# A change to a kernel

A Trainium2 kernel in raw Bass. Each change is traced through the code before it is run; then its result is given, and at the end why.

## The inputs

From the reference program:

~~~python
kernel_name = 'mk_gps_d1_gnn_r8_508ab7'
~~~

The reference program's inputs, by name, type and shape:

~~~text
x: float32 [1250, 1024]
src: int32 [20000]
dst: int32 [20000]
L0_gnn_W: float32 [1024, 1024]
L0_gnn_b: float32 [1024]
L0_mix_Wq: float32 [1024, 1024]
L0_mix_bq: float32 [1024]
L0_mix_Wk: float32 [1024, 1024]
L0_mix_bk: float32 [1024]
L0_mix_Wv: float32 [1024, 1024]
L0_mix_bv: float32 [1024]
L0_mix_Wo: float32 [1024, 1024]
L0_mix_bo: float32 [1024]
L0_mix_orf: float32 [256, 64]
L0_ffn_gate_w: float32 [8, 1024]
L0_ffn_gate_b: float32 [8]
L0_ffn_expert_w: float32 [8, 1024, 1024]
L0_ffn_expert_b: float32 [8, 1024]
~~~

## The kernel

This version passes the check below. Parts that the changes do not touch are left out, as marked.

~~~python
from contextlib import ExitStack
import concourse.bass as bass
from concourse import mybir
P = 128
N, D = 1250, 1024
TT = -(-N // P)
NP = TT * P
LAST = N - (TT - 1) * P
KT = D // P
CW = 512
NC = D // CW
H, DK, M = 16, 64, 256
MH = M // P
# ... lines 14 to 16 left out
PAIRS = -(-EDGES // PAIR) + 1
MAXT = (2 * N + 2 * (P - 1)) // P + 1 + 2 * (E - 2) + 1
FAR = 4096
# ... lines 20 to 26 stand in the diff
EPS_PHI = 1e-6
QW = 256
NQ = D // QW
# ... lines 30 to 35 left out
START = 5
PHI_SCALE = float(DK) ** -0.25
SQ_SCALE = (1.0 / (2.0 * DK ** 0.5) / PHI_SCALE) ** 0.5
# ... lines 39 to 47 left out
ds = bass.ds
def gps_layer(nc, x, dst_pairs, src_cols, dst_cols, wg, bg, wq, bq, wk, bk, wv, bv, wo, bo, orf,
              gate_w, gate_b, expert_w, expert_b, out):
    x2n_half = [nc.dram_tensor(f"x2n_half{c}", [NP, CW], F32, kind="Internal").ap() for c in range(NC)]
    h_half = nc.dram_tensor("h_half", [TT, P, CW], F32, kind="Internal").ap()
    rests = nc.dram_tensor("count_rests", [TT + 1, P, NP], F32R, kind="Internal").ap()
    y1 = nc.dram_tensor("y1_scratch", [NC, TT, P, CW], F32, kind="Internal").ap()
    ctx = ExitStack()
    with ctx:
        def sem(name):
            return ctx.enter_context(nc.semaphore(name))
        def keep(name, shape, dt, where=ctx):
            return where.enter_context(nc.sbuf_tensor(name, shape, dt))
# ... lines 61 to 69 stand in the diff
        deg = keep("deg", [P, TT], F32)
        biasT = keep("biasT", [P, 3, KT], F32)
        PB = ctx.enter_context(nc.psum_tensor("PB", [P, 8 * 512], F32))
        s0 = ExitStack()
        s1 = ExitStack()
        hrf = keep("hrf", [P, 2, TT, QW], F32, s1)
        s1.close()
        hr = keep("hr", [P, 2, TT, QW], F32R, s0)
        s1 = ExitStack()
        wqh0 = keep("wqh0", [P, KT, QW], F32R, s1)
        wql0 = keep("wql0", [P, KT, QW], F32R, s1)
        iota = keep("iota", [P, NP], F16, s1)
        sc = keep("sc", [P, 2 * PAIRS], F32, s1)
        dc = keep("dc", [P, 2 * PAIRS], F32, s1)
        s1.close()
        hh = keep("hh", [P, 2, TT, QW], F32R, s0)
        s0.close()
# ... lines 87 to 90 left out
        attnT = keep("attnT", [P, KT, NP], F32, s0)
        s0.close()
        s0 = ExitStack()
        xg = keep("xg", [P, NC, CW], F32, s0)
        s1 = ExitStack()
        mwh1 = keep("mwh1", [P, KT, D], F32R, s1)
        s1.close()
        s1 = ExitStack()
# ... lines 99 to 102 left out
        s1.close()
        s0.close()
        slot0 = keep("slot0", [P, D * TT], F32)
        pa = ExitStack()
        xh = keep("xh", [P, KT, NP], F32R, pa)
        xl = keep("xl", [P, KT, NP], F32R, pa)
# ... lines 109 to 118 stand in the diff
        pb.close()
        pb = ExitStack()
        sci = keep("sci", [P, 2 * PAIRS], I32, pb)
# ... lines 122 to 134 left out
        pb.close()
        pb = ExitStack()
        ATf = keep("ATf", [P, TT, NP], F32, pb)
        pb.close()
        AT = keep("AT", [P, TT, NP], F32R, pa)
# ... lines 140 to 142 left out
        pb = ExitStack()
        wqh1 = keep("wqh1", [P, KT, QW], F32R, pb)
        wql1 = keep("wql1", [P, KT, QW], F32R, pb)
        ohs = keep("ohs", [P, 4, NP], BF16, pb)
# ... lines 147 to 149 left out
        degacc = keep("degacc", [P, NP], F32, pb)
        dscr = keep("dscr", [P, P], F32, pb)
        rngi = keep("rngi", [1, 4, TT], I32, pb)
        spill = keep("spill", [P, 2, QW], F32, pb)
        lsum = keep("lsum", [P, TT], F32, pb)
# ... lines 155 to 160 stand in the diff
        keep("hw_first", [P, 2, 2, KT, P], F32, pb)
        xrow = keep("xrow", [P, RING, QW], F32, pb)
        resty = keep("resty", [P, QW], F32, pb)
        pb.close()
        hw = keep("hw", [P, 3, 2, KT, P], F32R, pa)
        pb = ExitStack()
        bob = keep("bob", [P, D], F32, pb)
# ... lines 168 to 176 stand in the diff
        pa.close()
        last_raw = ohs[:, 0:2, :].rearrange("p a n -> p (a n)").bitcast(F32)
# ... lines 179 to 184 left out
        pa.close()
        x2 = keep("x2", [P, TT, D], F32)
        pr = ExitStack()
# ... lines 188 to 252 left out
        def bank(b, n=CW):
            return PB[:, 512 * b:512 * b + n]
# ... lines 255 to 298 left out
        class Rows:
            def __init__(self, name, chunks):
# ... lines 301 to 303 left out
                self.wready = sem(f"{name}_wready")
# ... lines 305 to 308 left out
        ro = Rows("ro", NC)
# ... lines 310 to 320 left out
        a_cst = sem("a_cst")
# ... lines 322 to 330 left out
        exp_done = sem("exp_done")
        kph_ready = sem("kph_ready")
        qph_ready = sem("qph_ready")
        kv_done = sem("kv_done")
        kv_evac = sem("kv_evac")
# ... lines 336 to 341 stand in the diff
        s_xhat = sem("s_xhat")
        x2t_done = sem("x2t_done")
# ... lines 344 to 374 left out
        def apart(eng):
            eng.sem_inc(s_apart, 1)
# ... lines 377 to 394 left out
        def graph_over(eng):
            eng.wait_ge(g_free, TILES)
            for i in range(RING):
                eng.wait_ge(g_out[i], stored(i, TILES))
        def rest_tiles(eng):
            eng.wait_ge(rest_count, 1)
            return eng.value_load(fixi[0:1, 0:1], min_val=1, max_val=TT * TT)
# ... lines 402 to 404 left out
        def block_of(i):
            return nc.s_assert_within(i, 0, TT - 1, skip_runtime_bounds_check_because="n is below TT * TT, and 205 / 2048 is a tenth for it")
# ... lines 407 to 413 stand in the diff
            sp.dma_start(sci[:, :], src_cols).then_inc(s_edges[1], 16)
            sp.dma_start(dci[:, :], dst_cols).then_inc(s_edges[2], 16)
# ... lines 416 to 424 left out
            for i in range(SPILL, TILES):
                q, t = i // TT, i % TT
                if i == DEG_AT:
                    sp.wait_ge(at_done, TT)
                    sp.dma_start(bg0, bg[:, 0:CW].rearrange("a (s n) -> a s n", n=QW).broadcast_to([P, 2, QW])).then_inc(s_bias[3], 16)
                sp.wait_ge(tile_evac, i + 1)
                sp.dma_start(h_half[t, :, (q % 2) * QW:(q % 2 + 1) * QW], spill[:, i % 2, :]).then_inc(h_stored[i % 2], 16)
            def load_weights(r, w, c):
                for k in range(KT):
                    i = KT * c + k
                    if i >= 4:
                        sp.wait_ge(r.wready, i - 3)
# ... lines 437 to 449 left out
            sp.dma_start(bob[:, :], bo.broadcast_to([P, D])).then_inc(s_bias[4], 16)
# ... lines 451 to 456 left out
            sp.dma_start(bg1[:, :, :], bg[:, CW:D].rearrange("a (s n) -> a s n", n=QW).broadcast_to([P, 2, QW])).then_inc(s_bias[3], 16)
            sp.dma_start(hraw[:, :, :], wk[0]).then_inc(a_raw, 16)
            for u in range(TILES):
# ... lines 460 to 466 left out
                if u == TT + 4:
                    sp.wait_ge(a_w, START + 1)
                    sp.dma_start(hraw[:, :, :], wv[0]).then_inc(a_raw, 16)
            sp.wait_ge(g_done, TILES)
            sp.dma_start(qf[:, 0:M], orf).then_inc(a_orf, 16)
            sp.wait_ge(a_w, START + 2)
            sp.dma_start(hraw[:, :, :], wq[0]).then_inc(a_raw, 16)
            with sp.Fori(1, KT) as j:
                for i, w in enumerate((wk, wv, wq)):
                    sp.wait_ge(a_w, START + 3 * j + i)
                    sp.dma_start(hraw[:, :, :], w[ds(j, 1)].rearrange("a p k n -> (a p) k n")).then_inc(a_raw, 16)
# ... lines 478 to 482 left out
            sp.dma_start(gb[:, :], gate_b.broadcast_to([P, E])).then_inc(s_bias[6], 16)
# ... lines 484 to 486 left out
            with sp.Fori(1, TT // 2) as g:
                for i in range(2):
                    sp.wait_ge(ro.free, 2 * g + 1 + i)
                    sp.dma_start(yrow[:, i, :], y1[0, ds(2 * g + i, 1)].rearrange("a p n -> (a p) n")).then_inc(o_y[i], 16)
# ... lines 491 to 496 left out
            def load_bias(e):
                sp.dma_start(ebb[:, :], expert_b[ds(e, 1)].broadcast_to([P, D])).then_inc(eb_ready, 16)
# ... lines 499 to 553 left out
        def _(pool):
# ... lines 555 to 589 left out
            for t in range(TT):
                pool.wait_ge(ln_a, 3 * t + 3)
                g.tensor_scalar(varx[:, t:t + 1], ssq[:, t:t + 1], 1.0 / D, EPS_LN, ALU.mult, ALU.add).then_inc(s_rstd, 1)
# ... lines 593 to 595 left out
                g.tensor_scalar(xn_tile(t), xn_tile(t), negmean[:, t:t + 1], rstd[:, t:t + 1], ALU.add,
                                ALU.mult).then_inc(s_xn, 1)
            def low_quarter(q):
                for k in range(KT):
                    i = KT * q + k
                    pool.wait_ge(w_high, i + 1)
                    g.tensor_tensor(wql[q % 2][:, k, :], raw_g[:, i % 4, :], wqh[q % 2][:, k, :].bitcast(F32),
                                    ALU.subtract).then_inc(w_ready, 1)
            def degrees(b):
                pool.wait_ge(at_evac, b + 3)
                pool.wait_ge(s_pchain, b + 1)
                g.tensor_tensor(degacc[:, :], degacc[:, :], counts(b), ALU.add).then_inc(s_pchain, 1)
                pool.wait_ge(s_pchain, b + 2)
                g.tensor_tensor(counts(b).bitcast(F32R), counts(b), AT[:, b, :].bitcast(F32), ALU.subtract).then_inc(rest_made, 1)
# ... lines 610 to 626 left out
            def split_head(j, i):
# ... lines 628 to 632 left out
                g.tensor_tensor(hw[:, i, 1], hraw[:, :, :], hw[:, i, 0].bitcast(F32), ALU.subtract).then_inc(a_w, 1)
            rest_pool = rest_tiles(pool)
            def load_rest(b, t):
                g.dma_start(restb[:, :], rests[ds(b, 1), :, ds(t * P, P)].rearrange("a p n -> (a p) n")).then_inc(rest_ready, 16)
# ... lines 637 to 639 left out
            def add_rests(q):
                with pool.Fori(0, rest_pool) as n:
                    b, t = rest_tile(n)
                    k = rest_pool * q + n
                    pool.wait_ge(rest_taken, k + START + 1)
# ... lines 645 to 647 left out
                    g.dma_start(y1[q // 2, ds(t, 1), :, (q % 2) * QW:(q % 2 + 1) * QW].rearrange("a p n -> (a p) n"), resty[:, :],
                                accum_op=ALU.add).then_inc(rest_added, 16)
# ... lines 650 to 654 left out
            for u in range(TILES):
# ... lines 656 to 659 left out
                g.tensor_tensor(xrow[:, u % RING, :], xrow[:, u % RING, :], bob[:, q * QW:(q + 1) * QW], ALU.add).then_inc(xb_ready, 1)
# ... lines 661 to 668 left out
            def split_slab(r, c, k):
# ... lines 670 to 672 left out
                g.tensor_tensor(wl[c][:, k, :], raw[:, k % 4, :], wh[c][:, k, :].bitcast(F32), ALU.subtract).then_inc(r.wready, 1)
            graph_over(pool)
            g.memset(orfn[:, :, :].bitcast(F32), -1.0).then_inc(a_cst, 1)
            g.memset(vt[:, :, :, DK:DK + 1], 1.0).then_inc(a_cst, 1)
            g.memset(tk[:, :, N:NP].bitcast(F32), 0.0).then_inc(a_cst, 1)
# ... lines 678 to 684 stand in the diff
            g.tensor_tensor(orfn[0:64, 0], qf[0:64, 0:M], orfh[0:64, :].bitcast(F32), ALU.subtract).then_inc(a_cst, 1)
            g.tensor_tensor(orfn[64:128, 1], qf[64:128, 0:M], orfh[64:128, :].bitcast(F32), ALU.subtract).then_inc(a_cst, 1)
            pool.wait_ge(a_cst, 10)
            split_head(0, 2)
# ... lines 689 to 695 stand in the diff
            attention_over(pool)
            split_weights(ro, 1)
            g.iota(iota8[:, :, :], [[0, TT], [1, E]], base=0, channel_multiplier=0,
                   allow_small_or_imprecise_dtypes=True).then_inc(s_route_const, 1)
            g.iota(thr[:, :, :], [[0, E], [P, TT]], base=P, channel_multiplier=0,
                   allow_small_or_imprecise_dtypes=True).then_inc(s_route_const, 1)
# ... lines 702 to 716 left out
            def low(k):
                pool.wait_ge(mw_high, k + 1)
                g.tensor_tensor(mwl0[:, k, :], mraw[0][:, k, :], mwh0[:, k, :].bitcast(F32),
                                ALU.subtract).then_inc(mw_ready, 1)
            for t in range(TT):
                pool.wait_ge(s_mean, t + 1)
                g.tensor_scalar(varx[:, t:t + 1], aggr[:, t, 1:2], EPS_LN, None, ALU.add).then_inc(s_rstd2, 1)
# ... lines 724 to 727 left out
            def gather_half(T, c):
                pool.wait_ge(mt_trans, START + 2 * T - 1 + c if c else START + 2 * T - 1)
                apart(pool)
                g.tensor_copy(here[:, c:c + 1], slots[:, ds(T, 1)]).then_inc(here_ready, 1)
# ... lines 732 to 742 left out
            def aim(T):
                apart(pool)
                g.tensor_copy(there[:, :], target[:, ds(T, 1)]).then_inc(there_ready, 1)
            def add_tile(T):
# ... lines 747 to 750 left out
                g.indirect_dma_start(out[:, :], bass.IndirectOffsetOnAxis(ap=there[:, 0:1], axis=0),
                                     ybuf[:, :, :].rearrange("p c n -> p (c n)"), None, bounds_check=N - 1,
                                     oob_is_err=False, compute_op=ALU.add).then_inc(y_added, 16)
# ... lines 754 to 774 left out
        def _(act):
            a = nc.scalar
            for b in range(TT):
                act.wait_ge(s_x[b], 16)
                act.wait_ge(ln_a, 3 * b)
                a.activation(junk, xn_tile(b), ACT.Identity, accum_out=sums[:, b:b + 1]).then_inc(ln_a, 1)
                act.wait_ge(ln_a, 3 * b + 1)
                a.mul(negmean[:, b:b + 1], sums[:, b:b + 1], -1.0 / D).then_inc(ln_a, 1)
# ... lines 783 to 792 left out
            def rest_squares(b):
                act.wait_ge(rest_made, b + 1)
                a.activation(PB[:, 1536 * (b % 2):1536 * (b % 2) + NP], counts(b), ACT.Square, accum_out=lsum[:, b:b + 1]).then_inc(rest_sum, 1)
# ... lines 796 to 818 left out
            for i in range(TILES):
# ... lines 820 to 830 left out
                if i < SPILL:
                    to = hrf[:, q, t, :]
                else:
                    to = spill[:, i % 2, :]
                    if i >= SPILL + 2:
                        act.wait_ge(h_stored[i % 2], 16 * ((i - SPILL) // 2))
                a.activation(to, bank(7 - i % 2, QW), ACT.Copy).then_inc(tile_evac, 1)
# ... lines 838 to 852 left out
            act.wait_ge(a_cst, 10)
            act.wait_ge(s_bias[0], 48)
            act.wait_ge(xt_low, 2 * TT)
            def project(j, i, wi):
                c0, n = THIRDS[i % 3]
                act.wait_ge(proj_done, 6 + 9 * j + 3 * wi + i % 3 + 1)
                act.wait_ge(t_done, START + 6 * j + i)
                act.wait_ge(sq_ready, START + 6 * j + i)
                apart(act)
                a.activation(qf[:, 0:n], bank(i % 3, n), ACT.Identity,
                             bias=biasT[:, wi, ds(j, 1)]).then_inc(qf_ready, 1)
                act.wait_ge(qf_ready, 3 + 6 * j + i + 1)
                act.wait_ge(phi_done, START + 22 * j + KEYS_OVER[i])
                a.activation(tk[0:64, 0, c0:c0 + n], qf[0:64, 0:n], ACT.Copy)
                a.activation(tk[64:128, 1, c0:c0 + n], qf[64:128, 0:n], ACT.Copy).then_inc(t_hi, 1)
                one, two = squares[i % 2]
                act.wait_ge(s_done, START + 6 * j + i)
                a.activation(one[64:96, 0:n], qf[0:32, 0:n], ACT.Square, scale=SQ_SCALE)
                a.activation(two[64:96, 0:n], qf[32:64, 0:n], ACT.Square, scale=SQ_SCALE)
                a.activation(one[0:32, 0:n], qf[64:96, 0:n], ACT.Square, scale=SQ_SCALE)
                a.activation(two[0:32, 0:n], qf[96:128, 0:n], ACT.Square, scale=SQ_SCALE).then_inc(sq_ready, 1)
# ... lines 874 to 887 stand in the diff
                             bias=biasT[:, 1, ds(j, 1)]).then_inc(vt_ready, 1)
            def high_slab(k):
                act.wait_ge(ro.raw[k % 4], ro.before + 16 * (k // 4 + 1))
                a.activation(wh0[:, k, :], raw[:, k % 4, :], ACT.Copy).then_inc(ro.whigh, 1)
# ... lines 892 to 901 stand in the diff
                values(j, 1)
            def pair(j, last):
# ... lines 904 to 915 left out
                if not last:
# ... lines 917 to 922 left out
                if last:
                    for k in range(4, KT):
                        high_slab(k)
                    a.activation(sth[:, 0, 0:KT - 1], attnT[:, 0:KT - 1, 0:P], ACT.Copy).then_inc(first_high, 1)
# ... lines 927 to 949 left out
            for t in range(TT):
                if t < TT - 2:
                    act.wait_ge(ro.done, TT + t + 1)
# ... lines 953 to 963 left out
            a.activation(gd[:, 1, :], gd[:, 0, :], ACT.Exp).then_inc(s_ge, 1)
            def prepare(T, h):
                act.wait_ge(mt_trans, START + 2 * T + h + 1)
# ... lines 967 to 970 left out
            def scale_bias(T, e):
# ... lines 972 to 975 left out
                a.mul(ebg[:, :], ebb[:, :], gate[:, ds(T, 1)]).then_inc(bias_scaled, 1)
# ... lines 977 to 994 left out
        def _(dve):
# ... lines 996 to 1076 left out
            def take_rests(q):
                with dve.Fori(0, rest_dve) as n:
# ... lines 1079 to 1081 left out
                    dve.wait_ge(rest_over, k + START)
                    v.tensor_scalar(resty[:, :], bank(3, QW), dis[:, ds(at, 1)], None, ALU.mult).then_inc(rest_taken, 1)
            for u in range(TILES):
# ... lines 1085 to 1089 left out
                v.scalar_tensor_tensor(out=xrow[:, u % RING, :], in0=bank(4 + u % 4, QW), scalar=dis[:, t:t + 1],
                                       in1=xrow[:, u % RING, :], op0=ALU.mult, op1=ALU.add).then_inc(g_free, 1)
                for b in range(TT):
                    if q in (1, 2) and t == 2 + b * 7 // TT:
# ... lines 1094 to 1096 left out
                        v.tensor_tensor(hrf[:, q - 1, b, :], hrf[:, q - 1, b, :], bg1[:, q - 1, :], ALU.add).then_inc(h_bias, 1)
                        low_scaled(q + 1, b)
            take_rests(NQ - 1)
            def lows(r, src, T, p, at):
                dve.wait_ge(r.high, T + 1)
                v.tensor_tensor(stl[:, p], src[:, :, at], sth[:, p].bitcast(F32), ALU.subtract).then_inc(r.low, 1)
# ... lines 1103 to 1115 left out
            dve.wait_ge(a_cst, 10)
            def stack_lows(j, i):
                c0, n = THIRDS[i % 3]
                dve.wait_ge(qf_ready, 3 + 6 * j + i + 1)
                dve.wait_ge(phi_done, START + 22 * j + KEYS_OVER[i])
# ... lines 1121 to 1124 left out
                v.tensor_tensor(tk[0:64, 1, c0:c0 + n], qf[64:128, 0:n], tk[64:128, 1, c0:c0 + n].bitcast(F32),
                                ALU.subtract).then_inc(t_done, 1)
            def stack_squares(j, i):
                c0, n = THIRDS[i % 3]
                one, two = squares[i % 2]
                dve.wait_ge(sq_ready, START + 6 * j + i + 1)
                v.tensor_tensor(one[0:96, 0:n], one[0:96, 0:n], two[0:96, 0:n], ALU.add).then_inc(s_hi, 1)
                dve.wait_ge(s_hi, 2 * (6 * j + i) + 1)
                v.tensor_copy(nk[64:96, 0, c0:c0 + n], one[64:96, 0:n])
                v.tensor_copy(nk[0:32, 1, c0:c0 + n], one[0:32, 0:n]).then_inc(s_hi, 1)
            def stack_rests(j, i):
                c0, n = THIRDS[i % 3]
                one, two = squares[i % 2]
                dve.wait_ge(s_hi, 2 * (6 * j + i) + 2)
                v.tensor_tensor(nk[96:128, 0, c0:c0 + n], one[64:96, 0:n], nk[64:96, 0, c0:c0 + n].bitcast(F32), ALU.subtract)
                v.tensor_tensor(nk[32:64, 1, c0:c0 + n], one[0:32, 0:n], nk[0:32, 1, c0:c0 + n].bitcast(F32),
                                ALU.subtract).then_inc(s_done, 1)
            def stack(j, i):
                stack_lows(j, i)
                stack_squares(j, i)
                stack_rests(j, i)
            def key_eps(j, h, i):
# ... lines 1147 to 1157 stand in the diff
            def pair(j, last):
# ... lines 1159 to 1186 stand in the diff
                        keep_values(i - 2)
                key_eps(j, 0, 4)
                for i in range(2, 4):
                    keep_values(i)
                keep_products(0)
                for i in range(4):
                    key_eps(j, 1, i)
                stack(j, 3)
# ... lines 1195 to 1236 stand in the diff
                    key_eps(j + 1, 0, 0)
                else:
                    for k in range(6, KT):
# ... lines 1240 to 1247 stand in the diff
            pairs(dve, pair)
            def finish_residual(c, t, p, T, g):
                dve.wait_ge(o_y[p], 16 * (TT // 2 * c + g + 1))
                half = x2[:, ds(t, 1), ds(c * CW, CW)].rearrange("p a n -> p (a n)")
                v.tensor_tensor(half, bank(6 + p), yrow[:, p, :], ALU.add).then_inc(ro.free, 1)
                dve.wait_ge(ro.free, T + 3)
                v.bn_stats(stats[:, ds(t, 1), ds(c, 1), :].rearrange("p t c s -> p (t c s)"), half).then_inc(s_stats, 1)
            attention_over(dve)
            dve.wait_ge(ro.high, 1)
            v.tensor_tensor(stl[:, 0, KT - 1], attnT[:, KT - 1, 0:P], sth[:, 0, KT - 1].bitcast(F32), ALU.subtract).then_inc(ro.low, 1)
            row_pass(ro, attnT, finish_residual, 0)
            def normalize(t):
# ... lines 1260 to 1263 left out
                v.tensor_scalar(xhat[:, t % 2, :], x2[:, t, :], aggr[:, t, 0:1], rstd[:, t:t + 1], ALU.subtract,
                                ALU.mult).then_inc(s_xhat, 1)
            def first_low(k):
                dve.wait_ge(mw_high, k + 1)
                dve.wait_ge(mw_ready, k)
                v.tensor_tensor(mwl0[:, k, :], mraw[0][:, k, :], mwh0[:, k, :].bitcast(F32),
                                ALU.subtract).then_inc(mw_ready, 1)
            def choose(t):
                dve.wait_ge(lg_done, t + 1)
                v.tensor_tensor(lg[:, t, :], bank(4 + t % 2, E), gb[:, :], ALU.add).then_inc(lg_taken, 1)
# ... lines 1274 to 1277 left out
            for t in range(TT):
# ... lines 1279 to 1281 left out
                dve.wait_ge(ro.done, TT + t + 1)
                dve.wait_ge(o_y[p], 16 * (TT // 2 + t // 2 + 1))
                v.tensor_tensor(x2[:, t, CW:D], bank(6 + p), yrow[:, p, :], ALU.add).then_inc(ro.free, 1)
                dve.wait_ge(ro.free, TT + t + 3)
# ... lines 1286 to 1302 left out
            v.tensor_tensor(gd[:, 0, :], mx[:, :, 1:2].rearrange("p t a -> p (t a)"),
                            mx[:, :, 0:1].rearrange("p t a -> p (t a)"), ALU.subtract).then_inc(s_gd, 1)
# ... lines 1305 to 1315 left out
            v.tensor_tensor(both[:, :, :], oneh[:, 0], oneh[:, 1], ALU.add).then_inc(s_both, 1)
# ... lines 1317 to 1425 left out
        def _(pe):
            mm = nc.tensor.matmul
# ... lines 1428 to 1464 left out
            for i in range(TILES):
# ... lines 1466 to 1474 left out
                if i == REST_AT + 1:
                    pe.wait_ge(rest_sum, TT)
                    mm(bank(3, TT)[0:1, :], ones[:, 0:1], lsum[:, :], start=True, stop=True).then_inc(s_deg, 1)
# ... lines 1478 to 1488 left out
            def multiply_rests(q):
                with pe.Fori(0, rest_pe) as n:
# ... lines 1491 to 1493 left out
                    pe.wait_ge(rest_taken, k + START)
# ... lines 1495 to 1512 left out
            def row_tile(r, c, T, p):
                pe.wait_ge(r.low, T + 1)
                pe.wait_ge(r.free, T + 1)
                for k in range(KT):
                    pe.wait_ge(r.wready, KT * c + k + 1)
# ... lines 1518 to 1522 left out
            def project_third(j, wi, i, between=None):
                c0, n = THIRDS[i]
                pe.wait_ge(a_w, START + 3 * j + wi + 1)
                if wi == 0:
                    pe.wait_ge(qf_ready, 6 * j + i + 1)
                elif wi == 1:
                    pe.wait_ge(qf_ready, 3 + 6 * j + i + 1)
                else:
                    pe.wait_ge(vt_ready, 3 * j + i + 1)
                for k in range(KT):
                    mm(bank(i, n), hw[:, wi, 0, k, :], xh[:, k, c0:c0 + n], start=(k == 0), stop=False)
                    mm(bank(i, n), hw[:, wi, 0, k, :], xl[:, k, c0:c0 + n], start=False, stop=False)
                    ins = mm(bank(i, n), hw[:, wi, 1, k, :], xh[:, k, c0:c0 + n], start=False, stop=(k == KT - 1))
                    if between and k < KT - 1:
                        between(k)
                ins.then_inc(proj_done, 1)
            def key_features(j, h, i):
                f = 5 * h + i
                pe.wait_ge(exp_done, 22 * j + f + 1)
                pe.wait_ge(t_done, START + 6 * j + KEYS_NEED[i])
                pe.wait_ge(s_done, START + 1 + 6 * j + KEYS_NEED[i])
                for q in range(2):
                    at = slice((2 * i + q) * P, (2 * i + q + 1) * P)
                    o = bank(3 + f % 2)[:, q * M:(q + 1) * M]
                    mm(o, tk[:, h, at], orfh[:, :], start=True, stop=False)
                    ins = mm(o, nk[:, h, at], orfn[:, h], start=False, stop=True)
                ins.then_inc(phi_done, 1)
# ... lines 1550 to 1556 stand in the diff
                                                  vT[:, (t0 + q) * P:(t0 + q + 1) * P], ident[:, :])
                    ins.then_inc(aux_done, 1)
# ... lines 1559 to 1565 stand in the diff
                        ins = mm(bank(5)[:, m * (DK + 1):(m + 1) * (DK + 1)], kphi[0:n, t, m * P:(m + 1) * P],
                                 vt[0:n, t, h, :], start=(t == 0), stop=(t == TT - 1))
                    if last_one == MH * TT:
                        ins.then_inc(kv_done, 1)
                def query_features(h, i):
                    f = 10 + 6 * h + i
                    m = slice(i % 2 * P, i % 2 * P + P)
                    c0, n = THIRDS[i // 2]
                    pe.wait_ge(exp_done, 22 * j + f + 1)
                    pe.wait_ge(t_done, START + 6 * j + 4 + (i // 2 if h == 0 else 2))
                    pe.wait_ge(s_done, START + 1 + 6 * j + 4 + (i // 2 if h == 0 else 2))
# ... lines 1577 to 1597 stand in the diff
                turn_values(0)
                key_features(j, 0, 3)
                turn_values(1)
# ... lines 1601 to 1604 left out
                key_values(0, 0, MH * TT)
                key_features(j, 1, 1)
                project_third(j, 2, 0)
                key_features(j, 1, 2)
                key_features(j, 1, 3)
                project_third(j, 2, 1)
                key_features(j, 1, 4)
                project_third(j, 2, 2)
                key_values(1, 0, TT)
                query_features(0, 0)
# ... lines 1615 to 1649 stand in the diff
            key_features(0, 0, 0)
            project_third(0, 1, 1)
            pairs(pe, pair)
            with pe.Fori(0, TT // 2) as g:
                for p in range(2):
                    row_tile(ro, 0, 2 * g + p, p)
            def logits(t):
                if t >= 2:
                    pe.wait_ge(lg_taken, t - 1)
                for k in range(KT):
                    if k % 4 == 0:
                        pe.wait_ge(x2t_evac, 2 * t + k // 4 + 1)
                    ins = mm(bank(4 + t % 2, E), x2T[:, t % 2, k, :], gw[:, k, :], start=(k == 0), stop=(k == KT - 1))
# ... lines 1663 to 1784 left out
~~~

## The check

Each version is built for the chip and then run in the instruction-level simulator with its race detector on. The run must end, and the outputs must be finite and agree with the reference within bounds. A version can fail by a data race, a semaphore race, a deadlock, NaN or inf, wrong values, a read of memory that it has not written, or a refusal by the build. The simulator fills memory that was never written with NaN and refuses most reads of bytes that still belong to an earlier tile.

## Change 1, to the kernel above

~~~diff
--- before.py
+++ after.py
@@ -20,7 +20,6 @@
 CHUNKS = ((0, 512), (512, 512), (1024, NP - 1024))
 THIRDS = ((0, 418), (418, 416), (834, N - 834))
 KEYS_OVER = (-4, -2, 0, 7, 9, 10)
-TURNED = (-3, -2, -2, -1, 0)
 VALUE_TILES = ((0, 3), (3, 3), (6, 2), (8, 2))
 KEYS_NEED = (1, 2, 2, 3, 3)
 EPS_LN = 1e-5
@@ -61,9 +60,6 @@
         ident = keep("ident", [P, P], F32)
         ones = keep("ones", [P, P], F32)
         dis = keep("dis", [P, TT], F32)
-        sums = keep("sums", [P, TT], F32)
-        negmean = keep("negmean", [P, TT], F32)
-        ssq = keep("ssq", [P, TT], F32)
         varx = keep("varx", [P, TT], F32)
         rstd = keep("rstd", [P, TT], F32)
         mhalf = keep("mhalf", [P, TT], F32)
@@ -109,10 +105,13 @@
         pb = ExitStack()
         tk = keep("tk", [P, 2, NP], F32R, pb)
         nk = keep("nk", [P, 2, NP], F32R, pb)
-        qphi = keep("qphi", [P, MH, NP], F32, pb)
-        vT = qphi[:, 0, :]
-        kphi = keep("kphi", [P, TT, M], F32, pb)
-        att = kphi[:, :, 0:P]
+        ps = ExitStack()
+        qexp = keep("qexp", [P, MH, NP], F32, ps)
+        vT = qexp[:, 0, :]
+        kphi = keep("kphi", [P, TT, M], F32, ps)
+        ps.close()
+        ql = keep("ql", [P, MH, NP], F32R, pb)
+        qh = keep("qh", [P, MH, NP], F32R, pb)
         vt = keep("vt", [P, TT, 2, DK + 1], F32, pb)
         chunk = keep("chunk", [P, 3, THIRDS[0][1]], F32, pb)
         qf = chunk[:, 0, :]
@@ -155,6 +154,9 @@
         fixf = keep("fixf", [1, 1], F32, pb)
         fixi = keep("fixi", [1, 1], I32, pb)
         oddi = keep("oddi", [1, TT], I32, pb)
+        sums = keep("sums", [P, TT], F32, pb)
+        negmean = keep("negmean", [P, TT], F32, pb)
+        ssq = keep("ssq", [P, TT], F32, pb)
         pb.close()
         hraw = keep("hraw", [P, KT, P], F32, pa)
         pb = ExitStack()
@@ -168,9 +170,10 @@
         restb = keep("restb", [P, P], F32R, pb)
         bg1 = keep("bg1", [P, 2, QW], F32, pb)
         pb.close()
-        kvs = keep("kvs", [P, 2, MH, DK + 1], F32, pa)
+        kvh = keep("kvh", [P, MH, 2 * DK], F32R, pa)
+        kvl = keep("kvl", [P, MH, 2 * DK], F32R, pa)
+        eps = keep("eps", [P, 1], F32, pa)
         more_squares = keep("more_squares", [P, 2, THIRDS[0][1]], F32, pa)
-        rec = keep("rec", [P, TT // 2], F32, pa)
         squares = ((chunk[:, 1, :], chunk[:, 2, :]), (more_squares[:, 0, :], more_squares[:, 1, :]))
         orfh = keep("orfh", [P, M], F32R, pa)
         orfn = keep("orfn", [P, 2, M], F32R, pa)
@@ -336,6 +339,8 @@
         aux_done = sem("aux_done")
         aux_evac = sem("aux_evac")
         rec_done = sem("rec_done")
+        qh_ready = sem("qh_ready")
+        kv_high = sem("kv_high")
         s_stats = sem("s_stats")
         s_mean = sem("s_mean")
         s_rstd2 = sem("s_rstd2")
@@ -407,7 +412,7 @@
         def products_over(eng):
             eng.wait_ge(proj_done, 6 + 9 * KT)
         def attention_over(eng):
-            eng.wait_ge(aux_evac, 12 * KT + 2)
+            eng.wait_ge(aux_evac, 10 * KT + 2)
         @block.sync
         def _(sp):
             sp.dma_start(dpi[:, :], dst_pairs).then_inc(s_edges[0], 16)
@@ -678,7 +683,8 @@
             g.memset(nk[:, :, N:NP].bitcast(F32), 0.0).then_inc(a_cst, 1)
             g.memset(chunk[:, 1:3, :], 0.0).then_inc(a_cst, 1)
             g.memset(more_squares[:, :, :], 0.0).then_inc(a_cst, 1)
-            g.memset(qphi[:, :, N:NP], 1.0).then_inc(a_cst, 1)
+            g.memset(attnT[:, :, N:NP], 1.0)
+            g.memset(eps[:, :], EPS_PHI).then_inc(a_cst, 1)
             pool.wait_ge(a_orf, 16)
             g.tensor_copy(orfh[:, :], qf[:, 0:M]).then_inc(a_cst, 1)
             pool.wait_ge(a_cst, 8)
@@ -689,7 +695,7 @@
             with pool.Fori(0, KT - 1) as j:
                 pool.wait_ge(kph_ready, 10 * j + 1)
                 split_head(j + 1, 0)
-                pool.wait_ge(aux_done, START + 12 * j + 4)
+                pool.wait_ge(aux_done, START + 10 * j + 4)
                 split_head(j + 1, 1)
                 pool.wait_ge(qph_ready, 12 * j + 4)
                 split_head(j + 1, 2)
@@ -874,14 +880,13 @@
             def key_exp(j, h, i):
                 f = 5 * h + i
                 act.wait_ge(kv_done, START + 2 * j + h)
-                if h == 0:
-                    act.wait_ge(aux_done, START + 12 * j + TURNED[i])
+                act.wait_ge(aux_done, START + 10 * j)
                 act.wait_ge(phi_done, START + 22 * j + f + 1)
                 a.activation(kphi[:, 2 * i:2 * i + 2, :], bank(3 + f % 2).rearrange("p (t m) -> p t m", t=2),
                              ACT.Exp, scale=PHI_SCALE).then_inc(exp_done, 1)
             def values(j, i):
                 c0, n = THIRDS[i]
-                act.wait_ge(aux_done, START + 12 * j - 4)
+                act.wait_ge(aux_done, START + 10 * j)
                 act.wait_ge(proj_done, 6 + 9 * j + 3 + i + 1)
                 apart(act)
                 a.activation(vT[:, c0:c0 + n], bank(i, n), ACT.Identity,
@@ -892,10 +897,14 @@
             def query_exp(j, h, i):
                 f = 10 + 6 * h + i
                 c0, n = THIRDS[i // 2]
-                act.wait_ge(aux_done, START + 12 * j + 4 + 2 * h)
+                act.wait_ge(aux_done, START + 10 * j + 4 + (i // 2 + 1 if h else 0))
                 act.wait_ge(phi_done, START + 22 * j + f + 1)
-                a.activation(qphi[:, i % 2, c0:c0 + n], bank(3 + f % 2, n), ACT.Exp,
+                a.activation(qexp[:, i % 2, c0:c0 + n], bank(3 + f % 2, n), ACT.Exp,
                              scale=PHI_SCALE).then_inc(exp_done, 1)
+                act.wait_ge(exp_done, 2 + 22 * j + f + 1)
+                act.wait_ge(kv_done, START + 2 * j + 2)
+                a.activation(qh[:, i % 2, c0:c0 + n], qexp[:, i % 2, c0:c0 + n], ACT.Identity,
+                             bias=eps[:, :]).then_inc(qh_ready, 1)
             def begin_pair(j):
                 values(j, 0)
                 key_exp(j, 0, 0)
@@ -1147,11 +1156,12 @@
                 dve.wait_ge(exp_done, 2 + 22 * j + 5 * h + i + 1)
                 v.tensor_scalar(kphi[:, 2 * i:2 * i + 2, :], kphi[:, 2 * i:2 * i + 2, :], EPS_PHI, None,
                                 ALU.add).then_inc(kph_ready, 1)
-            def query_eps(j, h, i):
+            def query_low(j, h, i):
                 c0, n = THIRDS[i // 2]
-                dve.wait_ge(exp_done, 2 + 22 * j + 10 + 6 * h + i + 1)
-                v.tensor_scalar(qphi[:, i % 2, c0:c0 + n], qphi[:, i % 2, c0:c0 + n], EPS_PHI, None,
-                                ALU.add).then_inc(qph_ready, 1)
+                dve.wait_ge(qh_ready, 12 * j + 6 * h + i + 1)
+                v.scalar_tensor_tensor(out=ql[:, i % 2, c0:c0 + n], in0=qexp[:, i % 2, c0:c0 + n], scalar=EPS_PHI,
+                                       in1=qh[:, i % 2, c0:c0 + n].bitcast(F32), op0=ALU.add,
+                                       op1=ALU.subtract).then_inc(qph_ready, 1)
             def low_slab(k):
                 dve.wait_ge(ro.whigh, k + 1)
                 v.tensor_tensor(wl0[:, k, :], raw[:, k % 4, :], wh0[:, k, :].bitcast(F32), ALU.subtract).then_inc(ro.wready, 1)
@@ -1159,28 +1169,29 @@
                 def keep_values(i):
                     t0, nt = VALUE_TILES[i]
                     dve.wait_ge(kv_done, START + 2 * j)
-                    dve.wait_ge(aux_done, START + 12 * j + i + 1)
+                    dve.wait_ge(aux_done, START + 10 * j + i + 1)
                     v.tensor_copy(vt[:, t0:t0 + nt, :, 0:DK],
                                   bank(6 + i % 2, nt * P).rearrange("p (t h d) -> p t h d", t=nt, h=2)).then_inc(aux_evac, 1)
                 def keep_products(h):
-                    dve.wait_ge(aux_done, START + 12 * j)
+                    both_ = bank(5, MH * (DK + 1)).rearrange("p (m d) -> p m d", m=MH)
+                    sums_ = both_[:, :, DK:DK + 1].broadcast_to([P, MH, DK])
+                    vals, dens = slice(DK * h, DK * h + DK), slice(DK - DK * h, 2 * DK - DK * h)
+                    dve.wait_ge(aux_done, START + 10 * j + 7 * h)
                     dve.wait_ge(kv_done, START + 2 * j + h + 1)
-                    v.tensor_copy(kvs[:, h, :, :], bank(5, MH * (DK + 1)).rearrange("p (m d) -> p m d", m=MH)).then_inc(kv_evac, 1)
+                    v.tensor_copy(kvh[:, :, vals], both_[:, :, 0:DK])
+                    v.tensor_copy(kvh[:, :, dens], sums_).then_inc(kv_high, 1)
+                    dve.wait_ge(kv_high, 2 * j + h + 1)
+                    v.tensor_tensor(kvl[:, :, vals], both_[:, :, 0:DK], kvh[:, :, vals].bitcast(F32), ALU.subtract)
+                    v.tensor_tensor(kvl[:, :, dens], sums_, kvh[:, :, dens].bitcast(F32), ALU.subtract).then_inc(kv_evac, 1)
                 def keep_outputs(h, i):
-                    f = 4 + 2 * h + i
-                    half = bank(6 + f % 2, 5 * (DK + 1)).rearrange("p (t d) -> p t d", t=5)
-                    dve.wait_ge(aux_done, START + 12 * j + f + 1)
-                    dve.wait_ge(aux_evac, 2 + 12 * j + f)
-                    v.reciprocal(rec[:, :], half[:, :, DK:DK + 1].rearrange("p t a -> p (t a)")).then_inc(rec_done, 1)
-                    dve.wait_ge(rec_done, 4 * j + 2 * h + i + 1)
-                    v.tensor_tensor(att[:, 5 * i:5 * i + 5, DK * h:DK * h + DK], half[:, :, 0:DK],
-                                    rec[:, :].rearrange("p (t a) -> p t a", a=1).broadcast_to([P, 5, DK]),
-                                    ALU.mult).then_inc(aux_evac, 1)
-                def keep_turned(i):
-                    t0, nt = VALUE_TILES[i]
-                    dve.wait_ge(aux_done, START + 12 * j + 8 + i + 1)
-                    v.tensor_copy(attnT[:, ds(j, 1), t0 * P:(t0 + nt) * P].rearrange("p a n -> p (a n)"),
-                                  bank(6 + i % 2, nt * P)).then_inc(aux_evac, 1)
+                    f = 4 + 3 * h + i
+                    c0, n = THIRDS[i]
+                    vals, dens = slice(DK * h, DK * h + DK), slice(DK - DK * h, 2 * DK - DK * h)
+                    to = attnT[vals, ds(j, 1), c0:c0 + n].rearrange("p a n -> p (a n)")
+                    dve.wait_ge(aux_done, START + 10 * j + f + 1)
+                    v.reciprocal(to, bank(6 + f % 2, n)[dens, :]).then_inc(rec_done, 1)
+                    dve.wait_ge(rec_done, 6 * j + 3 * h + i + 1)
+                    v.tensor_tensor(to, bank(6 + f % 2, n)[vals, :], to, ALU.mult).then_inc(aux_evac, 1)
                 for i in range(1, 4):
                     key_eps(j, 0, i)
                     if i >= 2:
@@ -1195,42 +1206,45 @@
                 key_eps(j, 1, 4)
                 stack(j, 4)
                 stack(j, 5)
-                keep_products(1)
-                for i in range(6):
-                    query_eps(j, 0, i)
+                for i in range(4):
+                    query_low(j, 0, i)
                 keep_outputs(0, 0)
+                for i in range(4, 6):
+                    query_low(j, 0, i)
+                keep_outputs(0, 1)
                 if not last:
                     stack_lows(j + 1, 0)
                 else:
                     for k in range(2):
                         low_slab(k)
-                keep_outputs(0, 1)
-                if last:
+                keep_outputs(0, 2)
+                keep_products(1)
+                for i in range(2):
+                    query_low(j, 1, i)
+                if not last:
+                    stack_squares(j + 1, 0)
+                else:
                     for k in range(2, 4):
                         low_slab(k)
-                for i in range(2):
-                    query_eps(j, 1, i)
-                if not last:
-                    stack_squares(j + 1, 0)
-                query_eps(j, 1, 2)
+                for i in range(2, 4):
+                    query_low(j, 1, i)
                 if not last:
                     stack_rests(j + 1, 0)
-                for i in range(3, 6):
-                    query_eps(j, 1, i)
+                keep_outputs(1, 0)
+                for i in range(4, 6):
+                    query_low(j, 1, i)
                 if not last:
                     stack_lows(j + 1, 1)
-                keep_outputs(1, 0)
+                keep_outputs(1, 1)
                 if not last:
                     stack_squares(j + 1, 1)
                     stack_rests(j + 1, 1)
                 else:
                     for k in range(4, 6):
                         low_slab(k)
-                keep_outputs(1, 1)
+                keep_outputs(1, 2)
                 if not last:
                     stack_lows(j + 1, 2)
-                keep_turned(0)
-                keep_turned(1)
                 if not last:
                     stack_squares(j + 1, 2)
                     stack_rests(j + 1, 2)
@@ -1240,8 +1254,6 @@
                         low_slab(k)
                     dve.wait_ge(first_high, 1)
                     v.tensor_tensor(stl[:, 0, 0:KT - 1], attnT[:, 0:KT - 1, 0:P], sth[:, 0, 0:KT - 1].bitcast(F32), ALU.subtract)
-                keep_turned(2)
-                keep_turned(3)
             for i in range(3):
                 stack(0, i)
             key_eps(0, 0, 0)
@@ -1550,7 +1562,7 @@
             def pair(j, last):
                 def turn_values(i):
                     t0, nt = VALUE_TILES[i]
-                    pe.wait_ge(aux_evac, 12 * j + i + 1)
+                    pe.wait_ge(aux_evac, 10 * j + i + 1)
                     pe.wait_ge(vt_ready, 3 * j + (1, 2, 3, 3)[i])
                     for q in range(nt):
                         ins = nc.tensor.transpose(bank(6 + i % 2)[:, q * P:(q + 1) * P],
@@ -1559,7 +1571,7 @@
                 def key_values(h, first, last_one):
                     pe.wait_ge(kv_evac, START + 2 * j + h)
                     pe.wait_ge(kph_ready, 10 * j + 5 * h + 5)
-                    pe.wait_ge(aux_evac, 2 + 12 * j + 4)
+                    pe.wait_ge(aux_evac, 2 + 10 * j + 4)
                     for i in range(first, last_one):
                         m, t = i // TT, i % TT
                         n = LAST if t == TT - 1 else P
@@ -1577,21 +1589,28 @@
                     mm(bank(3 + f % 2, n), orfh[:, m], tk[:, h, c0:c0 + n], start=True, stop=False)
                     mm(bank(3 + f % 2, n), orfn[:, h, m], nk[:, h, c0:c0 + n], start=False, stop=True).then_inc(phi_done, 1)
                 def outputs(h, i):
-                    f = 4 + 2 * h + i
-                    pe.wait_ge(aux_evac, 12 * j + f + 1)
-                    pe.wait_ge(qph_ready, 12 * j + 6 * h + (4 if i == 0 else 6))
-                    for q in range(5):
-                        t = 5 * i + q
-                        for m in range(MH):
-                            ins = mm(bank(6 + f % 2)[:, q * (DK + 1):(q + 1) * (DK + 1)],
-                                     qphi[:, m, t * P:(t + 1) * P], kvs[:, h, m, :], start=(m == 0), stop=(m == MH - 1))
+                    f = 4 + 3 * h + i
+                    c0, n = THIRDS[i]
+                    pe.wait_ge(aux_evac, 10 * j + f + 1)
+                    pe.wait_ge(kv_evac, START + 2 * j + h + 1)
+                    pe.wait_ge(qph_ready, 12 * j + 6 * h + 2 * i + 2)
+                    o = bank(6 + f % 2, n)
+                    for m in range(MH):
+                        mm(o, kvh[:, m, :], qh[:, m, c0:c0 + n], start=(m == 0), stop=False)
+                        mm(o, kvl[:, m, :], qh[:, m, c0:c0 + n], start=False, stop=False)
+                        ins = mm(o, kvh[:, m, :], ql[:, m, c0:c0 + n], start=False, stop=(m == MH - 1))
                     ins.then_inc(aux_done, 1)
-                def turn(i):
-                    t0, nt = VALUE_TILES[i]
-                    pe.wait_ge(aux_evac, 12 * j + 8 + i + 1)
-                    for q in range(nt):
-                        ins = nc.tensor.transpose(bank(6 + i % 2)[:, q * P:(q + 1) * P], att[:, t0 + q, :], ident[:, :])
-                    ins.then_inc(aux_done, 1)
+                def around_first(k):
+                    if k % 4 == 2:
+                        query_features(0, 2 + k // 4)
+                def around_second(k):
+                    if k % 4 == 2:
+                        query_features(0, 4 + k // 4)
+                def around_third(k):
+                    if k == 1:
+                        outputs(0, 2)
+                    elif k in (0, 3, 5, 6):
+                        query_features(1, (0, None, None, 1, None, 2, 3)[k])
                 key_features(j, 0, 1)
                 project_third(j, 1, 2)
                 key_features(j, 0, 2)
@@ -1615,35 +1634,33 @@
                 key_values(1, TT, MH * TT)
                 query_features(0, 1)
                 if last:
-                    for i in range(2, 6):
+                    for i in range(2, 4):
                         query_features(0, i)
-                    query_features(1, 0)
-                else:
-                    project_third(j + 1, 0, 0, lambda k: query_features(0, 2 + k // 4) if k % 4 == 2 else None)
-                    project_third(j + 1, 0, 1, lambda k: query_features(0, 4 + k // 4) if k % 4 == 2 else None)
-                    query_features(1, 0)
-                pe.wait_ge(kv_evac, START + 2 * j + 1)
-                outputs(0, 0)
-                query_features(1, 1)
-                outputs(0, 1)
-                if last:
-                    for i in range(2, 5):
+                    outputs(0, 0)
+                    for i in range(4, 6):
+                        query_features(0, i)
+                    outputs(0, 1)
+                    for i in range(2):
+                        query_features(1, i)
+                    outputs(0, 2)
+                    for i in range(2, 4):
                         query_features(1, i)
                 else:
-                    project_third(j + 1, 0, 2, lambda k: query_features(1, 2 + k // 2) if k % 2 == 1 else None)
-                query_features(1, 5)
-                pe.wait_ge(kv_evac, START + 2 * j + 2)
+                    project_third(j + 1, 0, 0, around_first)
+                    outputs(0, 0)
+                    project_third(j + 1, 0, 1, around_second)
+                    outputs(0, 1)
+                    project_third(j + 1, 0, 2, around_third)
                 outputs(1, 0)
+                for i in range(4, 6):
+                    query_features(1, i)
                 outputs(1, 1)
                 if not last:
                     project_third(j + 1, 1, 0)
-                turn(0)
-                turn(1)
+                outputs(1, 2)
                 if not last:
                     key_features(j + 1, 0, 0)
                     project_third(j + 1, 1, 1)
-                turn(2)
-                turn(3)
             for i in range(3):
                 project_third(0, 0, i)
             project_third(0, 1, 0)
~~~

### Trace

1. The diff, hunk by hunk.
- `TURNED` is removed. `sums`, `negmean`, `ssq` move from the permanent area to a `pb` scope.
- `qphi`/`att` go. `qexp` (whose row 0 is `vT`) and `kphi` sit in scope `ps`, which closes. `ql` and `qh` then take the same bytes.
- `kvs`, `rec` become `kvh`, `kvl`, `eps`. New semaphores are `qh_ready` and `kv_high`. `attention_over` waits for `10 * KT + 2`.
- Pool: the memset of `qphi[:, :, N:NP]` becomes memsets of `attnT[:, :, N:NP]` and `eps`. One head-split wait is renumbered.
- ACT: `key_exp`, `values`, `query_exp` waits change, and `qh` is written.
- DVE: `query_low`, a new `keep_products` (bank 5) and a new `keep_outputs` (banks 6/7, `attnT`). `keep_turned` goes.
- PE: `outputs` is transposed and takes three thirds per head. `turn` goes and the issue order changes.

2. Counts. `aux_done` per pair is 4 turns + 6 outputs = 10. `aux_evac` is 4 `keep_values` + 6 `keep_outputs` = 10, and the printed waits imply an initial 2. `outputs(h, i)` has f = 4..9. For f = 4 the wait `10 * j + f + 1` = 10j+5 means 10j+3 real evacuations, so `keep_values(2)` has left bank 6. For f = 9 it is 10j+10, so f = 7 has left bank 7. `rec_done` gains 6 per pair and `6 * j + 3 * h + i + 1` matches. `kv_high` gains 2 and `qh_ready` gains 12, matching j = 0, a middle pair and j = 7.

3. `a_cst`: `orfn`, `vt`, `tk`, `nk`, `chunk`, `more_squares`, `eps` make 7, `orfh` makes 8, and the two `orfn` subtracts make 10. `wait_ge(a_cst, 8)` and `wait_ge(a_cst, 10)` still hold. The `attnT` memset has no increment, but the `eps` memset behind it has one. Each Pool core takes instructions in order, so the later completion covers both.

4. Does `qh` destroy `kphi` while PE reads it? `act.wait_ge(kv_done, START + 2 * j + 2)` stands before the `qh` write, so both heads' `key_values` are over. The next pair's `key_exp` and `values` wait for `START + 10 * j`, all outputs of the pair before. For h = 1, `query_exp` waits for `4 + i // 2 + 1`, so output third i//2 of head 0 has been read. `ql` over `qexp` is an in-place elementwise write by one instruction. These aliases are ordered.

5. `kvh` for head 1 overwrites head 0: `aux_done, START + 10 * j + 7` covers f = 4, 5, 6. PE then needs `kv_evac, START + 2 * j + 2`. Bank 5 is held by the same semaphore until both `kvl` subtractions finish.

6. Operands. `kvh[:, m, :]` is 128 columns, and the moving operand has at most 418, so one bank suffices (1672 B). `reciprocal(to, bank[dens])` reads PSUM from partition 64 or 0 and writes the other half, the shift that `tk[0:64, 1]` from `qf[64:128]` already uses. Each new DVE operation has at most one PSUM input. `EPS_PHI` enters as an immediate, and `eps` as an ACT [P, 1] bias.

7. Issue order for a cycle. PE runs `outputs(0,0)` after third 0 of the next projection. It needs `qph_ready` 12j+2, given before DVE blocks in `keep_outputs(0,0)`. `outputs(0,2)` at k = 1 needs 12j+6, given by DVE before `keep_outputs(0,1)`. `stack_lows(j+1,0)` needs phi of (1,1), issued at k = 3, after it. `outputs(1,0)` needs `keep_products(1)` and 12j+8, both available by then. `outputs(1,2)` needs 12j+12, after `keep_outputs(1,0)`. No cycle closes in the printed lines. ACT's own order in `pair` is left out.

8. Space at the last `pa` peak:
- Permanent: 512 + 512 + 5·40 + 96 = 1320. With `slot0` 40960 it is 42280.
- `xh` and `xl` add 81920, giving 124200; `AT` adds 51200, giving 175400.
- `hraw` 4096 and `hw` 24576 give 204072.
- `kvh` + `kvl` 2048, `eps` 4, `more_squares` 3344, `orfh` 1024, `orfn` 2048 give 212540.

The Trainium skill's SBUF page gives about 208 KiB usable. That leaves a few hundred bytes before padding. Lines 140 to 142 are left out, so the total cannot be completed and no refusal follows from it.

9. `attnT[:, :, N:NP]` memset by Pool over the old `hr`/`hh` bytes: `graph_over(pool)` precedes it. The last rest products also read graph data. Pool's `restb` shares bytes with `more_squares`, which Pool memsets there too; the call lines of the rests are left out.

10. What the removed memset had covered. Old `qphi[:, :, N:NP]` served two readers: the old `outputs`, up to column 1280, and `vT = qphi[:, 0, :]`. The new `outputs` stops at 1250. What about `vT`?
- Writer: `values` writes `vT[:, c0:c0 + n]` with `THIRDS` (0,418), (418,416), (834,416), so columns 0 to 1249.
- Other writers of `qexp`: `query_exp`, again by `THIRDS`, up to 1249. `ql` is another tensor and also ends at 1249.
- Reader: `turn_values(3)` has `VALUE_TILES[3]` = (8, 2). For q = 1 it transposes `vT[:, (t0 + q) * P:(t0 + q + 1) * P]`, columns 1152 to 1279.

Columns 1250 to 1279 are therefore read, and nothing printed writes them under `qexp`.

11. Does a hidden line fill them? The Pool memset block is printed whole, and its increments add up to exactly 10 (step 3). None names `qexp` or `vT`, and the name `qexp` is new, so an unchanged hidden line could reach it only as `vT`. The new `attnT` fill is elsewhere. No line closes the question.

12. What lies there? `qexp` starts at 124200 + 20480 = 144680. Bytes 5000 to 5119 of its row fall in `AT[:, 4, 1250:1280]`, an earlier tensor. The data would be harmless numerically: the transpose puts it in partitions 98 to 127 of tile 9, and `key_values` takes only `vt[0:n]` with n = 98. The read itself still happens at j = 0, and it is of bytes still belonging to `AT`, or of unwritten bytes, which the check refuses.

13. Weighing. Waits, counts and operands hold in the printed lines. Space and ACT order remain partly unseen. The one certain fault on every schedule is the stale tail of `vT`, read in pair 0 by `turn_values(3)`. The forecast is a refused read of another tile's bytes.

Verdict before the run: it reads memory that it has not written, or goes out of bounds (chance of passing: 9 in 100).

### Result

The version failed with a semaphore race.

~~~text
SemaphoreRace: Pool (I-1456) increments semaphore 163:ro_whigh from 8 to 9 and is not ordered after DVE (I-5296)'s wait for it >= 7, which can be met by Activation (I-2726) (incremented it to 7) and also by this update: on hardware the wait may pass after either.
~~~

## Trying a fix

Pool's update takes `ro_whigh` from 8 to 9, while a DVE wait for at least 7 is not ordered before it. The first eight increments come from ACT's `high_slab`, and the wait for 7 is `low_slab(6)`. Pool reaches `split_weights(ro, 1)` after `attention_over(pool)`, now `aux_evac` at 10 * 8 + 2 = 82. The old last evacuation was `keep_turned(3)`, behind `low_slab(6)` and `low_slab(7)` in DVE order. With `keep_turned` removed, `keep_outputs(1, 2)` supplies the 82nd count, and the last slabs stand behind it. Pool is then ordered after neither the wait nor, by the message, the increments it counted. The last evacuation has to follow both slab waits. Moving the whole tail also restores that order for slab 7, for the `wready` increments and for `stl`; a new wait in Pool would protect less.

~~~diff
--- before.py
+++ after.py
@@ -1243,4 +1243,9 @@
                     for k in range(4, 6):
                         low_slab(k)
+                if last:
+                    for k in range(6, KT):
+                        low_slab(k)
+                    dve.wait_ge(first_high, 1)
+                    v.tensor_tensor(stl[:, 0, 0:KT - 1], attnT[:, 0:KT - 1, 0:P], sth[:, 0, 0:KT - 1].bitcast(F32), ALU.subtract)
                 keep_outputs(1, 2)
                 if not last:
@@ -1250,9 +1255,4 @@
                     stack_rests(j + 1, 2)
                     key_eps(j + 1, 0, 0)
-                else:
-                    for k in range(6, KT):
-                        low_slab(k)
-                    dve.wait_ge(first_high, 1)
-                    v.tensor_tensor(stl[:, 0, 0:KT - 1], attnT[:, 0:KT - 1, 0:P], sth[:, 0, 0:KT - 1].bitcast(F32), ALU.subtract)
             for i in range(3):
                 stack(0, i)
~~~

The 82nd `aux_evac` count now follows the waits for 7 and 8, so Pool's ninth increment is ordered behind them. No count changes. DVE now waits for ACT's last slabs and `first_high` before the last evacuation; no printed ACT or PE line on that path needs this evacuation, so a cycle is unlikely. The unfilled tail of `vT` and the `attnT` memset without its own increment remain risks that this fault may have hidden. Chance of passing: 63 in 100.

The patched version passed the check.

The run confirms that the order closes without a deadlock; the patched version was not run on a chip. It cures the fault. The first `stl` subtraction and its `first_high` wait move too, which the reported race did not need and no run tested alone. `keep_outputs(1, 2)` can no longer overlap ACT's last slabs.

## Why change 1 failed

An increment that a wait for at least a count did not count, and that could meet it in place of a counted one, must be ordered after that wait, or after the increments that the wait counted. The message reports the missing order; the second way is a settled point of how such waits are judged. Before the change, both last slab waits stood ahead of `keep_turned(2)` and `keep_turned(3)`, so the final evacuation carried them to Pool.

A chip can likely be harmed (not run): with ACT's seventh increment late, Pool's could make 7, and DVE would subtract an unwritten `wh0[:, 6, :]`. Nothing printed prevents this; three lines of `split_slab` are unseen. Pool's increment of `ro.whigh` is itself in a left-out line; that Pool makes it is known from the message.

The trace in hindsight. No step visited what `attention_over` had guaranteed. Step 1 lists `10 * KT + 2` and "`keep_turned` goes"; step 2 confirms the count but does not ask at which point of DVE's order it is now reached. `attention_over(pool)` followed by `split_weights(ro, 1)` was printed, as was `dve.wait_ge(ro.whigh, k + 1)`.

Step 13's "Waits, counts and operands hold in the printed lines" was false of the waits: the one in `attention_over(pool)` no longer covered `low_slab(6)` and `low_slab(7)`. The forecast of a refused read, made in steps 12 and 13, was false too. The tail of `vT`, columns 1250 to 1279, has no printed writer, but the patched version changes nothing there and passes, so the check does not refuse that read. Step 12 itself had found that the values go unused, since only `vt[0:n]` with n = 98 is taken; it then took for certain that the check refuses this read. Step 13's "certain fault on every schedule" had no support.

To carry over. When a removed or moved block made the last increment of a phase-end semaphore, list every wait on that engine that now falls after the new last increment, and check which other engine's increments to the same semaphores the phase-end wait releases. A corrected total does not restore that order.
